# Quantum-style attention, gated feed-forward, masked attention and expert-choice expert layer

A Trainium2 kernel in raw Bass, and a series of changes to it. Each change is traced through the code, then its result is given.

Each of the `B` batches passes through five stages named A, C, B, E and D, and every compute engine runs its own generator for the stages it takes part in. `together` advances these generators piece by piece in the order of a string such as `ACT_ORDER`; in one call stage A works on batch `b` while C, B, E and D work on batches `b - 1`, `b - 2`, `b - 3` and `b - 3`. Intermediate tensors live in fixed on-chip buffers and in the PSUM tensors `pa`, `pb`, `pc` and `pd`, and two DRAM scratch tensors, `v_rows_d` and `amps_d`, are used to move values and amplitudes to other partitions. Explicit semaphores, most with counts that grow with the batch number, order the accesses between engines and DMA queues. As the last batches finish, VectorE chooses 64 rows per batch and expert, GpSimd gathers them, and the expert results are added into `out`.

## The inputs

The reference program's inputs, by name, type and shape:

~~~text
L0_attn_query: float32 [32, 256, 128]
L0_attn_W_qkv: float32 [384, 128]
L0_attn_b_qkv: float32 [384]
L0_attn_W_out: float32 [128, 128]
L0_attn_b_out: float32 [128]
L0_attn_quantum_weights: float32 [4, 8, 8]
L0_attn_photonic_phases: float32 [16, 128]
L0_attn_entanglement_gates: float32 [3, 8, 4]
L0_attn_superposition_logits: float32 [4]
L0_ffn_w_gate: int32 [384, 128]
L0_ffn_w_up: int32 [384, 128]
L0_ffn_w_down: int32 [128, 384]
L1_attn_Wq: float32 [128, 128]
L1_attn_Wk: float32 [128, 128]
L1_attn_Wv: float32 [128, 128]
L1_attn_Wo: float32 [128, 128]
L1_ffn_Wg: float32 [8, 128]
L1_ffn_W1: float32 [8, 128, 512]
L1_ffn_b1: float32 [8, 512]
L1_ffn_W2: float32 [8, 512, 128]
L1_ffn_b2: float32 [8, 128]
~~~

## The kernel

This version passes the check below. Parts that the changes do not touch are left out, as marked.

~~~python
from contextlib import ExitStack
import concourse.bass as bass
from concourse import mybir
F32 = mybir.dt.float32
BF16 = mybir.dt.bfloat16
U32 = mybir.dt.uint32
I32 = mybir.dt.int32
ALU = mybir.AluOpType
ACT = mybir.ActivationFunctionType
AX = mybir.AxisListType.X
P = 128
T = 2
E = 128
NH, HD = 8, 16
NC = 4
DEPTH = 3
GW = (NH - 1) * HD
NQ, DQ = 4, 4
XG = 16
NGRP = T * P // XG
CI = NC * NH
HID = 384
NCH = HID // P
H1N, DK = 16, 8
NPAIR = H1N // 2
NX, CAP, FF = 8, 64, 512
NF = FF // P
GRP = 8
EPS = 1e-5
SIGN = 0x80000000
MASKED = 1e30
SEQ = [h for r in (0, 2, 1, 3) for h in range(r, 16, 4)]
TWO_PI = 6.283185307179586
PI_HALF = TWO_PI / 4
TURN_HI = 6.28125
TURN_LO = TWO_PI - TURN_HI
ROUND = 12582912.0
ARENA = 30464
DVE_A_STEPS = 15
DVE_C_STEPS = 18
DVE_B_STEPS = 12
DVE_D_STEPS = 8
POOL_START = "A7"
ACT_START = "A3S1A3"
PE_START = "S2A1S1A1S1"
DVE_START = "S1A2S5A2S2A2S1A2S1A2S1A2S1A2S1A2S1A1S1"
POOL_ORDER = "A1C1B1C1A6D1C1B1D1"
ACT_ORDER = "E7A1E1A1E3A1B1E4B1E9B1E3C1A1E3C1E4C1A1C1E4B1E2A1D1C1D1C1D2B1"
PE_ORDER = "E4A1E1A1E3B1E7B1E12B1E3D1B1D2C2D2C1"
DVE_ORDER = "C1A1C1A1C2B1C1B1C1E1C1E1C1A1E1C1A1C1E1C1E1C2E1C1A1C3E1A1C3A2E1B2A3B1A1B1D2B1A1D3A1B1A1C1B1C3D3A1D1A1C1"
def build(nc, A, out):
    x_in = A["L0_attn_query"]
    B = x_in.shape[0]
    ROWS = min(P, B * NX)
    HALVES = B * NX // ROWS
    NG = B // GRP
    assert B % GRP == 0 and ROWS * HALVES == B * NX
    ctx = ExitStack()
    with ctx:
        def sb(name, shape, dt=F32):
            return ctx.enter_context(nc.sbuf_tensor(name, shape, dt))
        def psum(name, shape, dt=F32):
            return ctx.enter_context(nc.psum_tensor(name, shape, dt))
        sems = {}
        def S(name):
            if name not in sems:
                sems[name] = ctx.enter_context(nc.semaphore(name))
            return sems[name]
# ... lines 69 to 87 left out
        v_rows_d = nc.dram_tensor("v_rows_scratch", (P, T * E), F32, kind="Internal").ap()
        amps_d = nc.dram_tensor("amps_scratch", (P, T * NH * CI), F32, kind="Internal").ap()
        xn4_d = nc.dram_tensor("xn4_scratch", (B, T * P, E), F32, kind="Internal").ap()
        w_qkv_t = sb("w_qkv_t", [P, 3 * E])
        w_out_t = sb("w_out_t", [P, NQ, E])
        w_gate_t = sb("w_gate_t", [P, HID])
        w_up_t = sb("w_up_t", [P, HID])
# ... lines 95 to 104 left out
        ones_row = sb("ones_row", [1, P])
        ident = sb("ident", [P, P])
        ident_b = sb("ident_b", [P, P], BF16)
        mask_qk = sb("mask_qk", [P, 2, P], BF16)
# ... lines 109 to 138 left out
        v_sum = first("v_sum", [P, T, HD])
        v_sign = first("v_sign", [P, T, HD], U32)
        gate_sq = first("gate_sq", [P, 2, 4, GW])
        gate_m = first("gate_m", [P, 4, GW])
# ... lines 143 to 146 left out
        q_both = first("q_both", [P, T, E])
        gram = first("gram", [P, T, 3, NH * NH])
        pat = first("pat", [P, T, 2, NH * NH])
        pat_sq = first("pat_sq", [P, T, 2, NH * NH])
        pat2 = first("pat2", [P, T, NH * NH])
        pat_max = first("pat_max", [P, T * NH])
        pat_off = first("pat_off", [P, T * NH, NH])
        probs = first("probs", [P, NC * T * NH, NH])
        z_sum = first("z_sum", [P, NC * T * NH])
        z_inv = first("z_inv", [P, NC * T * NH])
        amps = first("amps", [P, T, NH, CI])
        mag = first("mag", [P, 2, 512])
        clipped = first("clipped", [P, 2, 512])
        prod = first("prod", [P, 2, 1024])
        prod_third = first("prod_third", [P, T, 1024])
        v_diag = first("v_diag", [P, NGRP, XG * HD])
        amps_t = first("amps_t", [P, NGRP, CI])
        x1 = first("x1", [P, T, E])
        state = sb("state", [P, 2, T, 2, E])
        stats_b = first("stats_b", [P, T, 6])
        mv_b = first("mv_b", [P, T, 2])
        var_b = first("var_b", [P, T])
        rstd_b = first("rstd_b", [P, T])
        shift_b = first("shift_b", [P, T])
        xn_b = sb("xn_b", [P, T, E])
# ... lines 172 to 193 left out
        n_max = first("n_max", [P, T, H1N])
        p_raw = first("p_raw", [P, 3, 3 * P])
        p_t = first("p_t", [P, 8, 3 * P])
        o_raw = first("o_raw", [P, 2 * T * P])
# ... lines 198 to 206 left out
        KEPT = 10
        NM = GRP // 2
# ... lines 209 to 242 left out
        def chain(sem, steps):
            n = [0]
            def link(eng, b, ins):
                n[0] += 1
                k = n[0]
                ins.then_inc(S(sem), 1)
                yield
                eng.wait_ge(S(sem), b * steps + k)
            return link, n
        def setup_sync(sp):
            def load(dst, src, name="w_in"):
                sp.dma_start(dst, src, allow_slow_non_contiguous=True).then_inc(S(name), 16)
            flat = lambda a, n: A[n].rearrange(a)
            load(raw[:, 0:384].rearrange("p (c e) -> p c e", c=3), A["L0_attn_W_qkv"].rearrange("(c p) e -> p c e", p=P), "qkv_in")
# ... lines 257 to 266 left out
        W_IN = 9 * 16
        def setup_scalar_dma(act):
            def load(dst, src):
                act.dma_start(dst, src, allow_slow_non_contiguous=True).then_inc(S("row_in"), 16)
            flat = lambda a, n: A[n].rearrange(a)
            load(row[:, 0:16], flat("a b -> (a b)", "L0_attn_photonic_phases")[0:15 * 129 + 1:129].rearrange("(o n) -> o n", o=1))
            load(row[:, 16:112], flat("a b c -> (a b c)", "L0_attn_entanglement_gates").rearrange("(o n) -> o n", o=1))
            load(row[:, 112:116], flat("a b c -> (a b c)", "L0_attn_quantum_weights")[0:3 * 64 + 1:64].rearrange("(o n) -> o n", o=1))
            load(row[:, 116:120], A["L0_attn_superposition_logits"].rearrange("(o n) -> o n", o=1))
            load(row[:, 120:248], A["L0_attn_b_out"].rearrange("(o n) -> o n", o=1))
        def load_experts(sp):
            sp.dma_start(w1[:, :, :], A["L1_ffn_W1"].rearrange("e h f -> h e f")).then_inc(S("experts_in"), 16)
            sp.dma_start(w2[:, :, :, :], A["L1_ffn_W2"].rearrange("e (c p) h -> p e c h", p=P)).then_inc(S("experts_in"), 16)
            with nc.allow_non_contiguous_dma("4096 single words, once"):
                sp.dma_start(b1[:, :, :], A["L1_ffn_b1"].rearrange("e (c p) -> p e c", p=P)).then_inc(S("experts_in"), 16)
            sp.dma_start(b2_row[:, :], A["L1_ffn_b2"].rearrange("(o e) h -> o (e h)", o=1)).then_inc(S("experts_in"), 16)
        EXPERTS_IN = 4 * 16
        def setup_gpsimd(g):
            def step(ins):
                ins.then_inc(S("pool_setup"), 1)
# ... lines 287 to 299 left out
        POOL_SETUP = 9
        def setup_vector(v):
            n = [0]
            def link(ins):
                n[0] += 1
                ins.then_inc(S("dve_setup"), 1)
                v.wait_ge(S("dve_setup"), n[0])
# ... lines 307 to 310 left out
            v.memset(xnt_a[:, :], 1.0).then_inc(S("ones_ready"), 1)
            v.memset(v_diag[:, :, :], 0.0).then_inc(S("v_diag_zero"), 1)
            v.wait_ge(S("ones_ready"), 4)
            link(v.memset(v_sums[0], 1.0))
# ... lines 315 to 398 left out
        def setup_scalar(act):
            act.wait_ge(S("angles"), 1)
            act.activation(sines, ang, ACT.Sin).then_inc(S("sines"), 1)
            act.activation(tmp[:, 48:52], tmp[:, 44:48], ACT.Exp).then_inc(S("sup_exp"), 1)
            yield
        def setup_tensor(pe):
            pe.wait_ge(S("row_in"), 5 * 16)
            pe.wait_ge(S("dve_setup"), 1)
            pe.matmul(pb[:, 0:248], ones_row[:, :], row[:, :], start=True, stop=True).then_inc(S("rows_ps"), 1)
            yield
            pe.wait_ge(S("pool_setup"), POOL_SETUP)
# ... lines 410 to 418 left out
            for c in range(3):
# ... lines 420 to 422 left out
                pe.transpose(pd[:, 3, cs], scaled_down[:, cs], ident[:, :])
            pe.wait_ge(S("w_out_scaled"), DQ)
            for d in range(DQ):
                pe.transpose(pb[:, d * 128:d * 128 + 128], wout_q[:, d, :], ident[:, :])
            pe.transpose(pc[:, 0:NX], raw_route, ident[0:NX, 0:NX]).then_inc(S("w_turned"), 1)
            yield
        heads = lambda a, n=NH: a.rearrange("p (i d) -> p i d", d=HD)
        def norm_scale(g, u, mv, var, rstd, shift, steps, done, applied):
            if not (isinstance(u, int) and u == 0):
                g.wait_ge(S(applied), 2 * u)
            g.tensor_tensor(var[:, :], mv[:, :, 1], eps_t[:, :], ALU.add).then_inc(S(steps), 1)
            g.tensor_tensor(shift[:, :], mv[:, :, 0], minus_one[:, :], ALU.mult).then_inc(S(steps), 1)
            g.wait_ge(S(steps), 3 * u + 2)
            g.tensor_tensor(rstd[:, :], var[:, :], neg_half[:, 0:2], ALU.pow).then_inc(S(steps), 1)
            g.wait_ge(S(steps), 3 * u + 3)
            g.tensor_tensor(shift[:, :], shift[:, :], rstd[:, :], ALU.mult).then_inc(S(done), 1)
        def norm_apply(act, src, rstd, shift, dst, done):
            for t in range(T):
                act.activation(dst[:, t, :], src[:, t, :], ACT.Identity, scale=rstd[:, t:t + 1], bias=shift[:, t:t + 1])\
                    .then_inc(S(done), 1)
# ... lines 443 to 446 left out
        def vector_a(v, b):
            count_a[0] = 0
            L = lambda ins: link_a(v, b, ins)
# ... lines 450 to 508 left out
        def vector_c(v, b):
            count_c[0] = 0
            L = lambda ins: link_c(v, b, ins)
# ... lines 512 to 514 left out
            yield from L(v.tensor_scalar(v_sign[:, :, :], v_sum[:, :, :].bitcast(U32), SIGN, None, ALU.bitwise_and))
            v.tensor_tensor(v4.bitcast(U32), v4.bitcast(U32), v_sign[:, :, :].unsqueeze(2).broadcast_to([P, T, NH, HD]),
                            ALU.bitwise_xor).then_inc(S("a_signed"), 1)
            yield
# ... lines 519 to 553 left out
            if not (isinstance(b, int) and b == 0):
                v.wait_ge(S("x2_ready"), b)
                v.wait_ge(S("b_xn"), 4 * b - 2)
            v.tensor_tensor(x1[:, :, :], x0[:, :, :], pa[:, :, 0:128], ALU.add).then_inc(S("x1_ready"), 1)
            assert count_c[0] == DVE_C_STEPS, count_c[0]
            yield
        def by_pair(a):
            return a.rearrange("p (i j d) -> p i j d", i=NH, d=HD)
        def over_j(a):
            return heads(a).unsqueeze(2).broadcast_to([P, NH, NH, HD])
        def over_i(a):
            return heads(a).unsqueeze(1).broadcast_to([P, NH, NH, HD])
        def vector_clip(v, b, h):
            v.wait_ge(S("a_mag"), 2 * b + h + 1)
            yield from link_c(v, b, v.tensor_scalar(mag[:, h, :], mag[:, h, :], 1e-6, 1.0, ALU.max, ALU.min))
            v.scalar_tensor_tensor(clipped[:, h, :].bitcast(U32), pa[:, h, :].bitcast(U32), SIGN,
                                   mag[:, h, :].bitcast(U32), ALU.bitwise_and, ALU.bitwise_or).then_inc(S("a_clip"), 1)
        def gpsimd_a(g, b):
            g.wait_ge(S("dve_a"), b * DVE_A_STEPS + 5)
            norm_scale(g, b, mv_a, var_a, rstd_a, shift_a, "a_scale", "a_rstd", "a_xn")
            yield
            g.wait_ge(S("a_ssq"), b + 1)
            of_tile = lambda a: a[:, :].rearrange("p (t n) -> p t n", t=T)
            for c in (slice(0, 16), slice(16, 24)):
                g.tensor_tensor(of_tile(rnorm)[:, :, c], of_tile(ssq)[:, :, c], of_tile(neg_half)[:, :, c],
                                ALU.pow).then_inc(S("a_rnorm"), 1)
                yield
            st = state[:, :, :, :, :].rearrange("p c t k n -> p c (t k) n")
            for l in range(1, DEPTH):
                g.wait_ge(S("a_state"), 3 * b + 1 + l)
                for c in range(2):
                    ins = g.tensor_tensor(gate_r[:, c, :, :], st[:, 1 - c, :, HD:E],
                                          c_cross[:, l, 0:GW].unsqueeze(1).broadcast_to([P, 4, GW]), ALU.mult)
                ins.then_inc(S("a_cross"), 1)
                yield
                g.wait_ge(S("a_m"), 3 * b + 1 + l)
                g.tensor_tensor(gate_m[:, :, :], gate_sq[:, 0, :, :], gate_sq[:, 1, :, :], ALU.add).then_inc(S("a_ctrl"), 1)
                yield
# ... lines 592 to 602 left out
        def scalar_a(act, b):
# ... lines 604 to 606 left out
            act.wait_ge(S("a_xnt"), b + 1)
            act.activation(xnt_a[0:E - 1, :].rearrange("p (t n) -> p t n", t=T), pa[0:E - 1, :, 384:512], ACT.Copy)\
                .then_inc(S("a_xnts"), 1)
            yield
            act.wait_ge(S("a_qkv"), b + 1)
            if not (isinstance(b, int) and b == 0):
                act.wait_ge(S("a_venc"), b)
            act.activation(qkv_sq[:, :].rearrange("p (t n) -> p t n", t=T), pa[:, :, 0:384], ACT.Square).then_inc(S("a_sq"), 1)
            act.activation(qkv[:, :, :], pa[:, :, 0:384], ACT.Copy).then_inc(S("a_qkvb"), 1)
            yield
            st = state[:, :, :, :, :].rearrange("p c t k n -> p (c t k) n")
# ... lines 618 to 623 left out
        def scalar_c(act, b):
# ... lines 625 to 628 left out
            by_circuit = probs[:, :, :].rearrange("p (t c i) j -> p t c i j", t=T, c=NC)
            for c in range(NC):
                e = act.activation(by_circuit[:, :, c, :, :], pat_off[:, :, :].rearrange("p (t i) j -> p t i j", t=T), ACT.Exp,
                                   scale=g_circuit[:, c:c + 1])
            e.then_inc(S("a_exp"), 1)
            yield
            act.wait_ge(S("a_probs"), b + 1)
            if not (isinstance(b, int) and b == 0):
                act.wait_ge(S("amps_out"), 16 * b)
            act.activation(amps[:, :, :, :].rearrange("p t j c -> p t c j"), probs[:, :, :].rearrange("p (t c) j -> p t c j", t=T),
                           ACT.Sqrt, bias=tiny[:, 0:1]).then_inc(S("a_amps"), 1)
            yield
            act.wait_ge(S("a_amps"), b + 1)
            act.dma_start(amps_d, amps[:, :, :, :].rearrange("p t j c -> p (t j c)")).then_inc(S("amps_out"), 16)
            yield
            for h in range(2):
                act.wait_ge(S("a_wsum"), 2 * b + h + 1)
                act.activation(mag[:, h, :], pa[:, h, :], ACT.Abs).then_inc(S("a_mag"), 1)
                yield
        def tensor_a(pe, b):
            if not (isinstance(b, int) and b < 2):
                pe.wait_ge(S("x1_ready"), b - 1)
            pe.wait_ge(S("a_xn"), 2 * b + 2)
            for t in range(T):
                mm = pe.transpose(pa[:, t, 384:512], xn_a[:, t, :], ident[:, :])
            mm.then_inc(S("a_xnt"), 1)
            yield
            pe.wait_ge(S("a_xnts"), b + 1)
            for t in range(T):
                mm = pe.matmul(pa[:, t, 0:384], xnt_a[:, t * P:t * P + P], w_qkv_t[:, :], start=True, stop=True)
            mm.then_inc(S("a_qkv"), 1)
            yield
        def tensor_c(pe, b):
            if not (isinstance(b, int) and b == B - 1):
                pe.wait_ge(S("a_qkvb"), b + 2)
            if not (isinstance(b, int) and b == 0):
                pe.wait_ge(S("x2_ready"), b)
            pe.wait_ge(S("v_spread"), 16 * XG * b + 16 * XG)
            pe.wait_ge(S("amps_spread"), 16 * b + 16)
            for h in range(2):
                for g in range(NGRP // 2):
                    n = NGRP // 2 * h + g
                    of_row = v_diag[:, n, :].rearrange("p (x d) -> p x d", d=HD)
                    for q in range(NQ):
                        mm = pe.matmul(pa[32 * q:32 * q + 32, h, g * 64:g * 64 + 64].rearrange("p (x d) -> p x d", d=DQ),
                                       amps_t[:, n, :], of_row[:, :, DQ * q:DQ * q + DQ], start=True, stop=True)
                mm.then_inc(S("a_wsum"), 1)
                yield
            pe.wait_ge(S("a_clip"), 2 * b + 2)
            of_tile = clipped[:, :, :].rearrange("p h (n k) -> p (h n) k", k=T * DQ)
            for t in range(T):
                for d in range(DQ):
                    mm = pe.matmul(pa[:, t, 0:128], of_tile[:, :, t * DQ + d], w_out_t[:, d, :], start=(d == 0), stop=(d == DQ - 1))
            mm.then_inc(S("a_y"), 1)
            yield
        def vector_norm(v, b, n, src):
            k0 = count_b[0]
            if n == 0 and not (isinstance(b, int) and b == 0):
                v.wait_ge(S("b_scale"), 6 * b - 1)
            for t in range(T):
                count_b[0] += 1
                v.bn_stats(stats_b[:, t, :], src[:, t, :]).then_inc(S("dve_b"), 1)
            yield
            v.wait_ge(S("dve_b"), b * DVE_B_STEPS + k0 + 2)
            v.memset(spare[:, n:n + 1], 0.0).then_inc(S("dve_b"), 1)
            count_b[0] += 1
            for t in range(T):
                count_b[0] += 1
                v.bn_aggr(mv_b[:, t, :], stats_b[:, t, :]).then_inc(S("dve_b"), 1)
        FFN_PARTS = ((slice(0, 2), slice(0, 2)), (slice(2, 3), slice(0, 1)))
        def vector_b(v, b):
            count_b[0] = 0
            L = lambda ins: link_b(v, b, ins)
# ... lines 702 to 704 left out
            for h, (cs, banks_of) in enumerate(FFN_PARTS):
                v.wait_ge(S("b_tanh"), 2 * b + h + 1)
                yield from L(v.scalar_tensor_tensor(tanh_g[:, cs, :], tanh_g[:, cs, :], 1.0, pa[:, banks_of, 0:256], ALU.add, ALU.mult))
                v.tensor_tensor(hid_t[:, cs, :], tanh_g[:, cs, :], pa[:, banks_of, 256:512], ALU.mult).then_inc(S("b_hid"), 1)
                yield
            v.wait_ge(S("b_ffn"), b + 1)
            if not (isinstance(b, int) and b == 0):
                v.wait_ge(S("x2_kept"), b)
            v.tensor_tensor(x2[:, :, :], x1[:, :, :], pa[:, 1, 0:256].rearrange("p (t n) -> p t n", t=T), ALU.add)\
                .then_inc(S("x2_ready"), 1)
            yield
# ... lines 716 to 719 left out
        def vector_e(v, b):
            for n in range(NPAIR):
                s = slice(2 * (n % 2), 2 * (n % 2) + 2)
                if n:
                    yield
                v.wait_ge(S("b_s"), NPAIR * b + n + 1)
                v.tensor_reduce(n_max[:, 0, 2 * n:2 * n + 2], pd[:, s, 0:128], AX, ALU.min)
                v.tensor_reduce(n_max[:, 1, 2 * n:2 * n + 2], pd[:, s, 128:384], AX, ALU.min).then_inc(S("b_m"), 1)
            yield
        def vector_d(v, b):
            count_d[0] = 0
            L = lambda ins: link_d(v, b, ins)
# ... lines 732 to 771 left out
        def gpsimd_b(g, b):
            for n in range(2):
                g.wait_ge(S("dve_b"), b * DVE_B_STEPS + (5, 12)[n])
                norm_scale(g, 2 * b + n, mv_b, var_b, rstd_b, shift_b, "b_scale", "b_rstd", "b_xn")
                yield
        def gpsimd_d(g, b):
            g.wait_ge(S("dve_d"), b * DVE_D_STEPS + 6)
            norm_scale(g, b, mv_d, var_d, rstd_d, shift_d, "d_scale", "d_rstd", "d_xn")
            yield
            g.wait_ge(S("b_rinv"), b + 1)
            g.tensor_tensor(gate_p_all[:, :, bass.ds(b * NX, NX)], r_exp[:, :, :],
                            r_inv[:, :].unsqueeze(2).broadcast_to([P, T, NX]), ALU.mult).then_inc(S("b_gate"), 1)
            yield
        def scalar_b(act, b):
# ... lines 786 to 788 left out
            act.wait_ge(S("b_xnt"), b + 1)
            act.activation(xnt_b[:, :], pa[:, 0, 0:256], ACT.Copy).then_inc(S("b_xnts"), 1)
            yield
            for h, (cs, banks_of) in enumerate(FFN_PARTS):
                act.wait_ge(S("b_gu"), 2 * b + h + 1)
                act.activation(tanh_g[:, cs, :], pa[:, banks_of, 0:256], ACT.Tanh, scale=0.5).then_inc(S("b_tanh"), 1)
                yield
            act.wait_ge(S("b_rstd"), 2 * b + 2)
# ... lines 797 to 800 left out
        def scalar_e(act, b):
# ... lines 802 to 811 left out
            for r in SEQ[0::4]:
                act.activation(q_m[:, r, :], pb[:, 0:256], ACT.Identity, scale=q_scale[:, r:r + 1]).then_inc(S("b_qk"), 1)
                yield
            for c in range(2):
# ... lines 816 to 829 left out
            def turned(s):
                act.wait_ge(S("b_p_read"), H1N * b + s + 1)
                if s >= 8:
                    act.wait_ge(S("b_pv"), 4 * b + s // 4 - 1)
                act.activation(p_t[:, s % 8, :], pb[:, 0:384], ACT.Copy).then_inc(S("b_pt"), 1)
            for s in range(H1N):
                yield
# ... lines 837 to 864 left out
        def tensor_b(pe, b):
# ... lines 866 to 870 left out
            pe.transpose(pa[:, 0, 0:128], xn_b[:, 0, :], ident[:, :])
            pe.transpose(pa[:, 0, 128:256], xn_b[:, 1, :], ident[:, :]).then_inc(S("b_xnt"), 1)
            yield
            pe.wait_ge(S("b_xnts"), b + 1)
            for c in range(NCH):
                if c == 2:
                    yield
                    pe.wait_ge(S("b_hid"), 2 * b + 1)
                pe.matmul(pa[:, c % 2, 0:256], w_gate_t[:, c * P:c * P + P], xnt_b[:, :], start=True, stop=True)
                mm = pe.matmul(pa[:, c % 2, 256:512], w_up_t[:, c * P:c * P + P], xnt_b[:, :], start=True, stop=True)
                if c:
                    mm.then_inc(S("b_gu"), 1)
            for c in range(NCH):
# ... lines 884 to 886 left out
                for t in range(T):
                    mm = pe.matmul(pa[:, 1, t * P:t * P + P], hid_t[:, c, t * P:t * P + P], w_down_t[:, c, :],
                                   start=(c == 0 and t == 0), stop=(c == NCH - 1), skip_group_check=True)
            mm.then_inc(S("b_ffn"), 1)
            yield
        def tensor_e(pe, b):
# ... lines 893 to 895 left out
            for t in range(T):
                mm = pe.transpose(pc[:, t * P:t * P + P], xn_e[:, t, :], ident[:, :])
            mm.then_inc(S("e_xnt"), 1)
            yield
            pe.wait_ge(S("e_xnts"), b + 1)
            for k in range(2):
                pe.matmul(pb[:, k * 256:k * 256 + 256], w_l1[:, k * P:k * P + P], xnt_e[:, :], start=True, stop=True)
            for t in range(T):
                mm = pe.matmul(pc[:, 256 + t * P:384 + t * P], xnt_e[:, t * P:t * P + P], w_l1[:, 256:384], start=True, stop=True)
            mm.then_inc(S("b_qkv"), 1)
            def on_diagonal(o):
                return o.rearrange("p (a n) -> p a n", n=P)[:, 0:3:2, :]
            def scores(n):
# ... lines 909 to 915 left out
                for _, o in heads_of:
                    pe.matmul(on_diagonal(o), ident_b[:, :], mask_qk[:, :, :], start=True, stop=False, skip_group_check=True)
                for (g, r), o in heads_of:
                    rows_of = slice(32 * g, 32 * g + 32)
                    pe.matmul(o[:, 0:128], q_m[rows_of, r, 0:P], k_t[rows_of, 0:P], start=False, stop=True, skip_group_check=True)
                for (g, r), o in heads_of:
                    rows_of = slice(32 * g, 32 * g + 32)
                    mm = pe.matmul(o[:, 128:384], q_m[rows_of, r, P:2 * P], k_t[rows_of, :], start=False, stop=True,
                                   skip_group_check=True)
                mm.then_inc(S("b_s"), 1)
            def turn(s):
                pe.wait_ge(S("b_e"), H1N * b + s + 1)
                if s:
                    pe.wait_ge(S("b_pt"), H1N * b + s)
                for j in range(3):
                    mm = pe.transpose(pb[:, j * P:j * P + P], p_raw[:, s % 3, j * P:j * P + P], ident[:, :])
                mm.then_inc(S("b_p_read"), 1)
            def values(q):
                if q == 0:
                    pe.wait_ge(S("b_v"), b + 1)
                pe.wait_ge(S("b_pt"), H1N * b + 4 * q + 4)
                strips = [(SEQ[4 * q + j], p_t[:, (4 * q + j) % 8, :], pc[32 * j:32 * j + 32, q // 2 * 256:q // 2 * 256 + 256])
                          for j in range(4)]
                for h, p, o in strips:
                    pe.matmul(o, v_one[:, 0, h, :], p[:, 0:256], start=(q % 2 == 0), stop=False, skip_group_check=True)
                for h, p, o in strips:
                    mm = pe.matmul(o[:, 128:256], v_one[:, 1, h, :], p[:, 256:384], start=False, stop=(q % 2 == 1),
                                   skip_group_check=True)
                mm.then_inc(S("b_pv"), 1)
            yield
# ... lines 946 to 960 left out
        def tensor_d(pe, b):
            pe.wait_ge(S("b_oraw"), b + 1)
            for k in range(2 * T):
                mm = pe.transpose(pd[:, 3, k * P:k * P + P], o_raw[:, k * P:k * P + P], ident[:, :])
            mm.then_inc(S("b_o9"), 1)
            yield
            pe.wait_ge(S("b_on"), b + 1)
            pe.transpose(pd[:, 3, 0:128], o_n[:, 0, :], ident[:, :])
            pe.transpose(pd[:, 3, 128:256], o_n[:, 1, :], ident[:, :]).then_inc(S("b_ot"), 1)
            yield
            pe.wait_ge(S("b_ots"), b + 1)
            for t in range(T):
                mm = pe.matmul(pd[:, 3, 256 + t * P:384 + t * P], o_t[:, t * P:t * P + P], w_o[:, :], start=True, stop=True)
            mm.then_inc(S("b_attn"), 1)
            yield
            pe.wait_ge(S("d_xn"), 2 * b + 2)
            for t in range(T):
                mm = pe.transpose(pd[:, 3, t * P:t * P + P], xn_d[:, t, :], ident[:, :])
            mm.then_inc(S("d_xnt"), 1)
            yield
            pe.wait_ge(S("d_xnts"), b + 1)
            for t in range(T):
                mm = pe.matmul(pd[:, 3, 256 + t * NX:256 + t * NX + NX], xnt_d[:, t * P:t * P + P], w_route_t[:, :],
                               start=True, stop=True)
            mm.then_inc(S("b_logits"), 1)
            yield
        tiles = lambda a: a.rearrange("(t p) e -> p t e", p=P)
        def load_x(sp, b):
            if not (isinstance(b, int) and b == 0):
                sp.wait_ge(S("a_xn"), 2 * b)
            sp.dma_start(x_land[:, :, :], tiles(x_in[b])).then_inc(S("x_in"), 16)
        def load_x0(sp, b):
            if not (isinstance(b, int) and b == 0):
                sp.wait_ge(S("x1_ready"), b)
            sp.dma_start(x0[:, :, :], tiles(x_in[b])).then_inc(S("x0_in"), 16)
        def send_values(sp, b):
            if isinstance(b, int) and b == 0:
                sp.wait_ge(S("v_diag_zero"), 1)
            else:
                sp.wait_ge(S("a_wsum"), 2 * b)
            sp.wait_ge(S("a_signed"), b + 1)
            sp.dma_start(v_rows_d, v_enc[:, :, :].rearrange("p t n -> p (t n)")).then_inc(S("v_out"), 16)
        def spread_values(sp, b):
            sp.wait_ge(S("v_out"), 16 * b + 16)
            of_row = v_rows_d.rearrange("(g x) (t j d) -> (x t) j g d", x=XG // T, t=T, d=HD)
            for x in range(XG):
                sp.dma_start(v_diag[NH * x:NH * x + NH, :, HD * x:HD * x + HD], of_row[x]).then_inc(S("v_spread"), 16)
        def spread_amps(sp, b):
            sp.wait_ge(S("amps_out"), 16 * b + 16)
            sp.dma_start(amps_t[:, :, :], amps_d.rearrange("(g x) (t j c) -> (x t j) g c", x=XG // T, t=T, c=CI)).then_inc(S("amps_spread"), 16)
        def sync_d(sp, b):
            sp.wait_ge(S("x3_ready"), b + 1)
            sp.dma_start(tiles(out[b]), x3[:, :, :]).then_inc(S("x3_gone"), 16)
            sp.wait_ge(S("d_xn"), 2 * b + 2)
            sp.dma_start(tiles(xn4_d[b]), xn_d[:, :, :]).then_inc(S("xn4_gone"), 16)
        R = ROWS
        HALF = [slice(h * CAP, h * CAP + CAP) for h in range(2)]
        def half_rows(h):
            return pa[0:R, 1, 0:256] if h == 0 else pb[0:R, 0:256]
        def half_lists(h, kind):
            bank = pa[:, 0, :] if h == 0 else pc[:, :]
            return bank[:, kind * R:kind * R + R]
        def tensor_rows(pe, h):
            pe.wait_ge(S("b_gate"), B // HALVES * (h + 1))
            for t in range(T):
                mm = pe.transpose(half_rows(h)[:, t * P:t * P + P], gate_p_all[:, t, h * R:h * R + R], ident[:, :])
            mm.then_inc(S("rows_turned"), 1)
        def tensor_lists(pe, h):
            pe.wait_ge(S("listed"), 2 * h + 2)
            for kind in range(2):
                mm = pe.transpose(half_lists(h, kind), g_twice[0:R, h, kind, :], ident[0:R, 0:R])
            mm.then_inc(S("lists_turned"), 1)
        def tensor_b2(pe, i):
            if i:
                pe.wait_ge(S("b2_spread"), i)
            mm = pe.matmul(pa[:, 1, :], ones_row[:, :], b2_row[:, i * 512:i * 512 + 512], start=True, stop=True)
            mm.then_inc(S("b2_turned"), 1)
        def vector_b2(v, i):
            v.wait_ge(S("b2_turned"), i + 1)
            v.tensor_copy(b2_all[:, i * 4:i * 4 + 4, :].rearrange("p e h -> p (e h)"), pa[:, 1, :]).then_inc(S("b2_spread"), 1)
        CHOOSE_STEPS = 1 + 3 * (CAP // 8)
        def vector_half(v, h):
            n = [h * CHOOSE_STEPS]
            def link(ins):
                n[0] += 1
                ins.then_inc(S("dve_choose"), 1)
                v.wait_ge(S("dve_choose"), n[0])
            v.wait_ge(S("rows_turned"), h + 1)
            link(v.tensor_copy(g_rows[0:R, h, :], half_rows(h)))
            left = g_rows
            for k in range(CAP // 8):
                yield
                top = slice(8 * k, 8 * k + 8)
                link(v.max(g_val[0:R, h, top], left[0:R, h, :]))
                link(v.max_index(g_at[0:R, h, top], g_val[0:R, h, top], left[0:R, h, :]))
                link(v.match_replace(g_left[0:R, h, :], g_val[0:R, h, top], left[0:R, h, :], -1.0))
                left = g_left
            yield
            for kind, got in enumerate((g_at, g_val)):
                v.tensor_copy(g_twice[0:R, h, kind, :].rearrange("p (b s) -> p b s", b=2),
                              got[0:R, h, :].unsqueeze(1).broadcast_to([R, 2, CAP])).then_inc(S("listed"), 1)
            yield
        CHOSEN = 8
        PAIRS = B // 2 // HALVES
        NUMBERS = 2 * HALVES
# ... lines 1066 to 1080 left out
        def gpsimd_numbers(gp):
            gp.wait_ge(S("x1_ready"), B)
            for h in range(HALVES):
                for side in range(2):
                    if 2 * h + side:
                        gp.wait_ge(S("numbers"), 2 * h + side)
                    gp.iota(row_of_batch[HALF[side], h * PAIRS:h * PAIRS + PAIRS, :, :],
                            [[2 * T * P, PAIRS], [0, NX // 2], [T * P * (1 - 2 * side), 2]],
                            base=(2 * PAIRS * h + side) * T * P, channel_multiplier=0, allow_small_or_imprecise_dtypes=True).then_inc(S("numbers"), 1)
            gp.wait_ge(S("numbers"), NUMBERS)
        def gpsimd_gather(gp, k):
# ... lines 1092 to 1103 left out
        def gpsimd_add(gp, g, e):
            gp.wait_ge(S("c_yexp"), NX * g + e + 1)
            for m in range(NM):
                if g or e:
                    gp.wait_ge(S(f"c_put_{m}"), 16 * (NX * g + e))
                c = (g * NM + m) * NX + e
                gp.indirect_dma_start(out.rearrange("b n e -> (b n) e"), bass.IndirectOffsetOnAxis(ap=chosen_row[:, c:c + 1], axis=0),
                                      y_exp[:, (NX * g + e) % KEPT, m, :], None, compute_op=ALU.add).then_inc(S(f"c_put_{m}"), 16)
        def gpsimd_experts(gp, g):
            if g < NG - 1:
                for m in range(NM):
                    gpsimd_gather(gp, (g + 1) * NM + m)
            if g == 0:
                gp.wait_ge(S("x3_gone"), 16 * B + 1)
            for e in range(NX):
                gpsimd_add(gp, g, e)
        def row_bank(g, i):
            return pa[:, i, :] if g == 0 else (pb, pc)[i][:, :]
        def tensor_turn(pe, g, m):
            pe.wait_ge(S(f"c_rows_in_{m}"), 16 * NX * g + 16 * NX)
            for i in range(2):
                if m:
                    pe.wait_ge(S("c_xsel"), GRP * g + 2 * (m - 1) + i + 1)
                for e in range(4):
                    mm = pe.transpose(row_bank(g, i)[:, e * P:e * P + P], x_rows[m][:, 4 * i + e, :], ident[:, :])
                mm.then_inc(S("c_turned"), 1)
        def scalar_turn(act, g, m):
            for i in range(2):
                act.wait_ge(S("c_turned"), GRP * g + 2 * m + i + 1)
                act.activation(x_sel[g % 2][:, 4 * i:4 * i + 4, 2 * m:2 * m + 2, :].rearrange("p e b s -> p e (b s)"),
                               row_bank(g, i).rearrange("p (e n) -> p e n", e=4), ACT.Copy).then_inc(S("c_xsel"), 1)
# ... lines 1135 to 1168 left out
        def tensor_experts(pe, g):
# ... lines 1170 to 1172 left out
            def up(e):
                for f in range(NF):
                    if g == 0 and e == 0 and f == 3:
                        pe.wait_ge(S("b_roff"), B)
                    if e:
                        pe.wait_ge(S("c_gelu"), NX * NF * g + NF * (e - 1) + f + 1)
                    pe.matmul(pd[:, f, :], w1[:, e, f * P:f * P + P], x_sel[g % 2][:, e, :, :].rearrange("p b s -> p (b s)"),
                              start=True, stop=True).then_inc(S("c_h"), 1)
            def down(e):
                n = NX * g + e
# ... lines 1183 to 1204 left out
        def tensor_first_rows(pe):
            pe.wait_ge(S("x1_ready"), B)
            pe.wait_ge(S("experts_in"), EXPERTS_IN)
            tensor_rows(pe, 0)
            pe.wait_ge(S("dve_choose"), 1)
        def tensor_first_lists(pe):
            pe.wait_ge(S("x2_ready"), B)
            tensor_lists(pe, 0)
            for i in range(2):
                tensor_b2(pe, i)
        def vector_first_lists(v):
            vector_lists(v, 0)
            for i in range(2):
                vector_b2(v, i)
        def spaced(eng, turn, steps):
            for m in range(NM):
                for _ in range(steps[m]):
                    yield
                turn(eng, 0, m)
        def pieces_of(order):
            runs = order.replace("A", " A").replace("B", " B").replace("C", " C").replace("D", " D").replace("E", " E").replace("S", " S").split()
            return "".join(r[0] * int(r[1:]) for r in runs)
        def together(eng, stages, at, order):
            run = {s: stages[s](eng, at[s]) for s in at if s in stages}
            for s in pieces_of(order):
                if s in run:
                    next(run[s])
            assert all(next(r, "end") == "end" for r in run.values())
# ... lines 1233 to 1242 left out
        def sequences(eng, order, **stages):
            together(eng, stages, {"A": 1, "C": 0}, order)
            together(eng, stages, {"A": 2, "C": 1, "B": 0}, order)
            together(eng, stages, {"A": 3, "C": 2, "B": 1, "E": 0, "D": 0}, order)
            with eng.Fori(4, B) as b:
                together(eng, stages, {"A": b, "C": b - 1, "B": b - 2, "E": b - 3, "D": b - 3}, order)
            together(eng, stages, {"C": B - 1, "B": B - 2, "E": B - 3, "D": B - 3}, order)
        LAST_BUT_ONE = {"B": B - 1, "E": B - 2, "D": B - 2}
        LAST = {"E": B - 1, "D": B - 1}
        block = ctx.enter_context(nc.Block())
        @block.sync
        def _(sp):
            load_x(sp, 0)
            setup_sync(sp)
            load_x(sp, 1)
            load_x0(sp, 0)
            load_experts(sp)
            for b in range(1, 3):
                load_x(sp, b + 1)
                send_values(sp, b - 1)
                spread_values(sp, b - 1)
                spread_amps(sp, b - 1)
                load_x0(sp, b)
            with sp.Fori(3, B - 1) as b:
                load_x(sp, b + 1)
                send_values(sp, b - 1)
                spread_values(sp, b - 1)
                spread_amps(sp, b - 1)
                sync_d(sp, b - 3)
                load_x0(sp, b)
            send_values(sp, B - 2)
            spread_values(sp, B - 2)
            spread_amps(sp, B - 2)
            sync_d(sp, B - 4)
            load_x0(sp, B - 1)
            send_values(sp, B - 1)
            spread_values(sp, B - 1)
            spread_amps(sp, B - 1)
            for k in range(3):
                sync_d(sp, B - 3 + k)
            sp.wait_ge(S("x3_gone"), 16 * B + 1)
            sp.wait_ge(S("xn4_gone"), 16 * B + 1)
            for m in range(NM):
                sp.wait_ge(S(f"c_put_{m}"), 16 * NX * NG)
        @block.gpsimd
        def _(g):
            setup_gpsimd(g)
            together(g, {"A": gpsimd_a}, {"A": 0, "S": 0}, POOL_START)
            stages = dict(A=gpsimd_a, C=gpsimd_c, B=gpsimd_b, D=gpsimd_d)
            sequences(g, POOL_ORDER, **stages)
            gpsimd_numbers(g)
            together(g, stages, LAST_BUT_ONE, POOL_ORDER)
            for k in range(NM):
                gpsimd_gather(g, k)
            together(g, stages, LAST, POOL_ORDER)
            for k in range(NG):
                gpsimd_experts(g, k)
        @block.scalar
        def _(act):
            setup_scalar_dma(act)
            act.wait_ge(S("pool_setup"), POOL_SETUP)
            together(act, {"A": scalar_a, "S": lambda act, b: setup_scalar(act)}, {"A": 0, "S": 0}, ACT_START)
            stages = dict(A=scalar_a, C=scalar_c, B=scalar_b, E=scalar_e, D=scalar_d)
            sequences(act, ACT_ORDER, **stages)
            together(act, stages, LAST_BUT_ONE, ACT_ORDER)
            beside(act, stages, LAST, ACT_ORDER, spaced(act, scalar_turn, (19, 8, 8, 99)), "E")
            act.wait_ge(S("experts_in"), EXPERTS_IN)
            for g in range(NG):
                scalar_experts(act, g)
        @block.tensor
        def _(pe):
            together(pe, {"A": tensor_a, "S": lambda pe, b: setup_tensor(pe)}, {"A": 0, "S": 0}, PE_START)
            stages = dict(A=tensor_a, C=tensor_c, B=tensor_b, E=tensor_e, D=tensor_d)
            sequences(pe, PE_ORDER, **stages)
            tensor_first_rows(pe)
            together(pe, stages, LAST_BUT_ONE, PE_ORDER)
            tensor_first_lists(pe)
            beside(pe, stages, LAST, PE_ORDER, spaced(pe, tensor_turn, (9, 7, 7, 99)), "E")
            for g in range(NG):
                tensor_experts(pe, g)
        @block.vector
        def _(v):
            for name in ("x3_gone", "xn4_gone"):
                v.sem_inc(S(name), 1)
            v.wait_ge(S("pool_setup"), POOL_SETUP)
            together(v, {"A": vector_a, "S": lambda v, b: setup_vector(v)}, {"A": 0, "S": 0}, DVE_START)
            stages = dict(A=vector_a, C=vector_c, B=vector_b, E=vector_e, D=vector_d)
            sequences(v, DVE_ORDER, **stages)
            first_half = vector_half(v, 0)
            next(first_half)
# ... lines 1333 to 1337 left out
_INS = ["L0_attn_query", "L0_attn_W_qkv", "L0_attn_b_qkv", "L0_attn_W_out", "L0_attn_b_out",
# ... lines 1339 to 1342 left out
def kernel(**inputs):
# ... lines 1344 to 1349 left out
    for name in _INS:
        a = _np.ascontiguousarray(inputs[name])
        arrays[f"in_{name}"] = a
        args[name] = nc.dram_tensor(f"in_{name}", a.shape, _mybir.dt.from_np(a.dtype), kind="ExternalInput").ap()
    shape = inputs["L0_attn_query"].shape
    out = nc.dram_tensor("out_x", shape, _mybir.dt.float32, kind="ExternalOutput").ap()
# ... lines 1356 to 1359 left out
~~~

## The check

Each version is built for the chip and then run in the instruction-level simulator with its race detector on. The run must end, and the outputs must be finite and agree with the reference within bounds. A version can fail by a data race (a PSUM bank conflict among them), a semaphore race, a deadlock, NaN or inf, wrong values, a read of memory that it has not written, or a refusal by the build. The simulator fills memory that was never written with NaN and refuses most reads of bytes that still belong to an earlier tile.

## Change 1, to the kernel above

~~~diff
--- before.py
+++ after.py
@@ -1005,6 +1005,9 @@
             of_row = v_rows_d.rearrange("(g x) (t j d) -> (x t) j g d", x=XG // T, t=T, d=HD)
             for x in range(XG):
                 sp.dma_start(v_diag[NH * x:NH * x + NH, :, HD * x:HD * x + HD], of_row[x]).then_inc(S("v_spread"), 16)
+        def send_amps(sp, b):
+            sp.wait_ge(S("a_amps"), b + 1)
+            sp.dma_start(amps_d, amps[:, :, :, :].rearrange("p t j c -> p (t j c)")).then_inc(S("amps_out"), 16)
         def spread_amps(sp, b):
             sp.wait_ge(S("amps_out"), 16 * b + 16)
             sp.dma_start(amps_t[:, :, :], amps_d.rearrange("(g x) (t j c) -> (x t j) g c", x=XG // T, t=T, c=CI)).then_inc(S("amps_spread"), 16)
@@ -1261,6 +1264,7 @@
                 load_x(sp, b + 1)
                 send_values(sp, b - 1)
                 spread_values(sp, b - 1)
+                send_amps(sp, b - 1)
                 spread_amps(sp, b - 1)
                 load_x0(sp, b)
             with sp.Fori(3, B - 1) as b:
~~~

The change adds a `send_amps` function that copies `amps` to `amps_d` from the sync queue, called for the first two batches, while the copy in `scalar_c` stays. Two things are to be checked: whether every wait on `amps_out` is met only by the copies it stands for, and whether writes to `amps_d` from both queues are ordered against the reads in `spread_amps`.

`for b in range(1, 3)` calls `send_amps(sp, b - 1)`, so batches 0 and 1 are copied from the sync queue, and `scalar_c` still issues its own `act.dma_start(amps_d, ...)` for every batch. Each copy adds 16 to `amps_out`, so batch 0 yields 32 and batches 0 and 1 together yield 64. `spread_amps(sp, 0)` waits for 16, which increments from either copy can fill. `spread_amps(sp, 2)` waits for 48, which the first two batches alone exceed, so it can read `amps_d` before batch 2 has landed.

For batch 0 both copies write the whole of `amps_d`. The one in `scalar_c` waits for `a_amps` to reach 1, and `send_amps` waits for the same count. Neither waits for the other's `amps_out`, and they sit on different queues. The Trainium skill's page "DMA: Bandwidth & Descriptors" leaves only a waited completion semaphore to order two DMAs.

Two writes of the scratch tensor are therefore unordered. This is met before the surplus count, since both writes may start once the first `ACT.Sqrt` ends. The surplus could give stale amplitudes on a chip as well.

Verdict: it fails with a data race.

Result: the version failed with a data race.

~~~text
RaceCondition: Single-core race (core 0)
WRITE(amps_scratch) without proper synchronization with prior op WRITE(amps_scratch) that updates amps_out to 16, but this WRITE only waited on amps_out >= 0. Both are SDMA packets (numbered per (queue, engine) ring, over the whole run, in the order their producers registered them): prior is packets on HWDGE queue of SP (qSPDynamicHW) engines 0,1,2,3,4,5,6,7,8,9,10,11,12,13,14,15 (#36 on engine 0); current is packets on HWDGE queue of Activation (qActDynamicHW) engines 0,1,2,3,4,5,6,7,8,9,10,11,12,13,14,15 (#5 on engine 0): different DMA queues, and nothing but a waited semaphore orders packet [cut]
[cut]
~~~

## Change 2, to the kernel above

~~~diff
--- before.py
+++ after.py
@@ -927,8 +927,8 @@
                 pe.wait_ge(S("b_e"), H1N * b + s + 1)
                 if s:
                     pe.wait_ge(S("b_pt"), H1N * b + s)
-                for j in range(3):
-                    mm = pe.transpose(pb[:, j * P:j * P + P], p_raw[:, s % 3, j * P:j * P + P], ident[:, :])
+                for j in range(0, 3):
+                    mm = pe.matmul(pb[:, j * P:j * P + P], p_raw[:, s % 3, j * P:j * P + P], ident[:, :], start=True, stop=True)
                 mm.then_inc(S("b_p_read"), 1)
             def values(q):
                 if q == 0:
~~~

The change replaces the three `pe.transpose` calls in `turn` with `pe.matmul` calls that take `p_raw` as stationary operand and `ident` as moving operand. Two things are to be checked: whether every element of the `p_raw` slot is written and finite when it is multiplied by `ident`, and whether `start=True` on each matmul leaves the other columns of `pb` intact.

`p_raw[:, s % 3, j * P:j * P + P]` for `j` of 0 to 2 covers all 384 columns of the slot on 128 partitions, the range that the transposes read. No writer of `p_raw` changes. In the passing kernel `turned` copies `pb[:, 0:384]` into `p_t`, and `values` contracts `p[:, 0:256]` and `p[:, 256:384]` over all partitions, so one NaN or inf in a slot would already spoil a column of `pc`. The slot is written and finite. A matmul gives `lhsT.T @ rhs`, here the transposed slice times `ident`: one product by 1 and 127 zeros per element.

The three matmuls write columns 0 to 127, 128 to 255 and 256 to 383 of `pb`. Each is a whole group, with `start=True, stop=True`. The Trainium skill's page "PSUM — Partial Sum Buffer" says that starting a group clears the bank's written bits and leaves data it does not write. No matmul printed here adds onto data in `pb`, so a cleared bit costs nothing.

Matmuls complete in program order, so `b_p_read` on the last `mm` covers all three before `turned` reads.

Verdict: it passes the check.

Result: the version passed the check.

## Change 3, on top of change 2

This one passes the check and is taken as given; later changes start from it.

~~~diff
--- before.py
+++ after.py
@@ -44,10 +44,10 @@
 ACT_START = "A3S1A3"
 PE_START = "S2A1S1A1S1"
 DVE_START = "S1A2S5A2S2A2S1A2S1A2S1A2S1A2S1A2S1A1S1"
-POOL_ORDER = "A1C1B1C1A6D1C1B1D1"
-ACT_ORDER = "E7A1E1A1E3A1B1E4B1E9B1E3C1A1E3C1E4C1A1C1E4B1E2A1D1C1D1C1D2B1"
-PE_ORDER = "E4A1E1A1E3B1E7B1E12B1E3D1B1D2C2D2C1"
-DVE_ORDER = "C1A1C1A1C2B1C1B1C1E1C1E1C1A1E1C1A1C1E1C1E1C2E1C1A1C3E1A1C3A2E1B2A3B1A1B1D2B1A1D3A1B1A1C1B1C3D3A1D1A1C1"
+POOL_ORDER = "A1C1B1C1A2C1A4D1B1D1"
+ACT_ORDER = "E7A1E1A1E3A1B1E6B1E6B1E5A1C1E2C1E4C1A1E3B1E3A1D1C1D1C1D1B1D1"
+PE_ORDER = "E4A1E1A1E3B1E7B1E12B1E3B1D3C2D2C1"
+DVE_ORDER = "C1A1C1A1C2B1C1B1E2C2A1C1E1C1E1C1A1C1E1C2E1C1A1C3E1A1C3A2B1E1B1A3B2A1D2B1A1D3A1B1A1B1C4D2A1D2A1C1"
 def build(nc, A, out):
     x_in = A["L0_attn_query"]
     B = x_in.shape[0]
@@ -156,7 +156,7 @@
         z_inv = first("z_inv", [P, NC * T * NH])
         amps = first("amps", [P, T, NH, CI])
         mag = first("mag", [P, 2, 512])
-        clipped = first("clipped", [P, 2, 512])
+        clipped = first("clipped", [P, T * DQ, P])
         prod = first("prod", [P, 2, 1024])
         prod_third = first("prod_third", [P, T, 1024])
         v_diag = first("v_diag", [P, NGRP, XG * HD])
@@ -566,8 +566,9 @@
         def vector_clip(v, b, h):
             v.wait_ge(S("a_mag"), 2 * b + h + 1)
             yield from link_c(v, b, v.tensor_scalar(mag[:, h, :], mag[:, h, :], 1e-6, 1.0, ALU.max, ALU.min))
-            v.scalar_tensor_tensor(clipped[:, h, :].bitcast(U32), pa[:, h, :].bitcast(U32), SIGN,
-                                   mag[:, h, :].bitcast(U32), ALU.bitwise_and, ALU.bitwise_or).then_inc(S("a_clip"), 1)
+            by_column = lambda a: a.bitcast(U32).rearrange("p (k n) -> p k n", k=T * DQ)
+            v.scalar_tensor_tensor(clipped[:, :, h * 64:h * 64 + 64].bitcast(U32), by_column(pa[:, h, :]), SIGN,
+                                   by_column(mag[:, h, :]), ALU.bitwise_and, ALU.bitwise_or).then_inc(S("a_clip"), 1)
         def gpsimd_a(g, b):
             g.wait_ge(S("dve_a"), b * DVE_A_STEPS + 5)
             norm_scale(g, b, mv_a, var_a, rstd_a, shift_a, "a_scale", "a_rstd", "a_xn")
@@ -638,9 +639,6 @@
             act.activation(amps[:, :, :, :].rearrange("p t j c -> p t c j"), probs[:, :, :].rearrange("p (t c) j -> p t c j", t=T),
                            ACT.Sqrt, bias=tiny[:, 0:1]).then_inc(S("a_amps"), 1)
             yield
-            act.wait_ge(S("a_amps"), b + 1)
-            act.dma_start(amps_d, amps[:, :, :, :].rearrange("p t j c -> p (t j c)")).then_inc(S("amps_out"), 16)
-            yield
             for h in range(2):
                 act.wait_ge(S("a_wsum"), 2 * b + h + 1)
                 act.activation(mag[:, h, :], pa[:, h, :], ACT.Abs).then_inc(S("a_mag"), 1)
@@ -665,20 +663,20 @@
                 pe.wait_ge(S("x2_ready"), b)
             pe.wait_ge(S("v_spread"), 16 * XG * b + 16 * XG)
             pe.wait_ge(S("amps_spread"), 16 * b + 16)
+            columns = lambda a: a.rearrange("p (t d g x) -> p g x t d", t=T, d=DQ, g=NGRP // 2)
             for h in range(2):
                 for g in range(NGRP // 2):
                     n = NGRP // 2 * h + g
-                    of_row = v_diag[:, n, :].rearrange("p (x d) -> p x d", d=HD)
+                    of_row = v_diag[:, n, :].rearrange("p (x t d) -> p x t d", t=T, d=HD)
                     for q in range(NQ):
-                        mm = pe.matmul(pa[32 * q:32 * q + 32, h, g * 64:g * 64 + 64].rearrange("p (x d) -> p x d", d=DQ),
-                                       amps_t[:, n, :], of_row[:, :, DQ * q:DQ * q + DQ], start=True, stop=True)
+                        mm = pe.matmul(columns(pa[32 * q:32 * q + 32, h, :])[:, g, :, :, :],
+                                       amps_t[:, n, :], of_row[:, :, :, DQ * q:DQ * q + DQ], start=True, stop=True)
                 mm.then_inc(S("a_wsum"), 1)
                 yield
             pe.wait_ge(S("a_clip"), 2 * b + 2)
-            of_tile = clipped[:, :, :].rearrange("p h (n k) -> p (h n) k", k=T * DQ)
             for t in range(T):
                 for d in range(DQ):
-                    mm = pe.matmul(pa[:, t, 0:128], of_tile[:, :, t * DQ + d], w_out_t[:, d, :], start=(d == 0), stop=(d == DQ - 1))
+                    mm = pe.matmul(pa[:, t, 0:128], clipped[:, t * DQ + d, :], w_out_t[:, d, :], start=(d == 0), stop=(d == DQ - 1))
             mm.then_inc(S("a_y"), 1)
             yield
         def vector_norm(v, b, n, src):
@@ -1005,6 +1003,9 @@
             of_row = v_rows_d.rearrange("(g x) (t j d) -> (x t) j g d", x=XG // T, t=T, d=HD)
             for x in range(XG):
                 sp.dma_start(v_diag[NH * x:NH * x + NH, :, HD * x:HD * x + HD], of_row[x]).then_inc(S("v_spread"), 16)
+        def send_amps(sp, b):
+            sp.wait_ge(S("a_amps"), b + 1)
+            sp.dma_start(amps_d, amps[:, :, :, :].rearrange("p t j c -> p (t j c)")).then_inc(S("amps_out"), 16)
         def spread_amps(sp, b):
             sp.wait_ge(S("amps_out"), 16 * b + 16)
             sp.dma_start(amps_t[:, :, :], amps_d.rearrange("(g x) (t j c) -> (x t j) g c", x=XG // T, t=T, c=CI)).then_inc(S("amps_spread"), 16)
@@ -1261,22 +1262,26 @@
                 load_x(sp, b + 1)
                 send_values(sp, b - 1)
                 spread_values(sp, b - 1)
+                send_amps(sp, b - 1)
                 spread_amps(sp, b - 1)
                 load_x0(sp, b)
             with sp.Fori(3, B - 1) as b:
                 load_x(sp, b + 1)
                 send_values(sp, b - 1)
                 spread_values(sp, b - 1)
+                send_amps(sp, b - 1)
                 spread_amps(sp, b - 1)
                 sync_d(sp, b - 3)
                 load_x0(sp, b)
             send_values(sp, B - 2)
             spread_values(sp, B - 2)
+            send_amps(sp, B - 2)
             spread_amps(sp, B - 2)
             sync_d(sp, B - 4)
             load_x0(sp, B - 1)
             send_values(sp, B - 1)
             spread_values(sp, B - 1)
+            send_amps(sp, B - 1)
             spread_amps(sp, B - 1)
             for k in range(3):
                 sync_d(sp, B - 3 + k)
~~~

## Change 4, on top of change 3

~~~diff
--- before.py
+++ after.py
@@ -925,8 +925,8 @@
                 pe.wait_ge(S("b_e"), H1N * b + s + 1)
                 if s:
                     pe.wait_ge(S("b_pt"), H1N * b + s)
-                for j in range(0, 3):
-                    mm = pe.matmul(pb[:, j * P:j * P + P], p_raw[:, s % 3, j * P:j * P + P], ident[:, :], start=True, stop=True)
+                for j in range(3):
+                    mm = pe.transpose(pb[:, j * P:j * P + P], p_raw[:, s % 3, j * P:j * P + P], ident[:, :])
                 mm.then_inc(S("b_p_read"), 1)
             def values(q):
                 if q == 0:
~~~

The change turns the three identity matmuls in `turn` back into `pe.transpose` calls on the same `p_raw` slices, writing the same columns of `pb`. Two things are to be checked: whether the transposes leave in `pb` the values and layout that the copy into `p_t` expects, and whether `b_e`, `b_pt` and `b_p_read` still order every access to `p_raw` and `pb`.

In the version it starts from, each matmul leaves the transposed 128 by 128 slice times `ident` in `pb[:, j * P:j * P + P]`. The Trainium skill's page "TensorE: Matmul & The Clock Gate" gives a transpose as `out = in.T @ identity`, the same element at the same place. `ident` is declared with the default `F32`, and `setup_tensor` also transposes into `pb` with it. A transpose replaces old data: `tensor_d` puts `o_raw`, then `o_n`, then `xn_d` through `pd[:, 3, 0:128]`. So `pb[:, 0:384]` holds what the copy into `p_t[:, s % 8, :]` reads.

`turn` waits for `b_e` of `H1N * b + s + 1` before it reads slot `s % 3`, and from `s` of 1 on for `b_pt` of `H1N * b + s`, the count raised when `turned(s - 1)` has emptied `pb`. `b_p_read` rises by one on the third transpose, 16 times a batch, and TensorE completes these in program order, so it covers all three. Engine, columns read, columns written, waits and increments are identical on both sides of the diff, so every ordering edge on `p_raw` and `pb` stands.

Verdict: it passes the check.

Result: the version passed the check.
